# A change to a kernel

A Trainium2 kernel in raw Bass. Each change is traced through the code before it is run; then its result is given, and at the end why.

## The inputs

From the reference program:

~~~python
kernel_name = 'mk_seq_postln_d2_jaxref_r8_f0d519'
~~~

The reference program's inputs, by name, type and shape:

~~~text
L0_attn_x: float32 [4, 1024, 128]
L0_attn_in_proj_w: float32 [772, 128]
L0_attn_conv_w: float32 [512, 4]
L0_attn_conv_b: float32 [512]
L0_attn_dt_bias: float32 [4]
L0_attn_A_log: float32 [4]
L0_attn_D: float32 [4]
L0_attn_norm_w: float32 [256]
L0_attn_out_proj_w: float32 [128, 256]
L0_attn_gate_w: float32 [512, 128]
L0_attn_up_w: float32 [512, 128]
L0_attn_down_w: float32 [128, 512]
L0_attn_mixer_scale: float32 [128]
L0_attn_mlp_scale: float32 [128]
L0_ffn_W: float32 [8, 128, 128]
L0_ffn_b: float32 [8, 128]
L0_ffn_Wg: float32 [8, 128]
L0_ffn_bg: float32 [8]
L1_attn_ln_g: float32 [128]
L1_attn_ln_b: float32 [128]
L1_attn_w_qkv: float32 [128, 384]
L1_attn_b_qkv: float32 [384]
L1_attn_w_rel: float32 [8, 16]
L1_attn_w_out: float32 [128, 128]
L1_attn_b_out: float32 [128]
L1_ffn_w_gate: float32 [128, 8]
L1_ffn_c_fc: float32 [8, 128, 384]
L1_ffn_c_proj: float32 [8, 192, 128]
~~~

## The kernel

This version passes the check below. Parts that the changes do not touch are left out, as marked.

~~~python
from contextlib import ExitStack
import numpy as np
import concourse.bass as bass
from concourse import mybir
F32 = mybir.dt.float32
BF16 = mybir.dt.bfloat16
I32 = mybir.dt.int32
U32 = mybir.dt.uint32
ALU = mybir.AluOpType
ACT = mybir.ActivationFunctionType
AX = mybir.AxisListType
P = 128
D = 128
B = 4
L = 1024
NT = L // P
HALF = L // 2
HT = NT // 2
# ... lines 19 to 27 left out
TOPK = 2
HEADS = 16
HD = D // HEADS
QUAD = 4
HALVES = 2 * HEADS // QUAD
# ... lines 33 to 37 left out
OWN_ROWS = len(PARTS) * HD
SCORE_ROWS = 2 * OWN_ROWS
QUADS = HEADS // 4
SHIFT_PARTS = 2
LEAD = 6
PAIRS_IN_SUMS = {1: 2, 2: 3, 3: 4, 4: 5, 5: 6, 6: 7}
MAXIMA_IN_SUMS = {0: (0, 1), 2: (2,), 3: (3,), 4: (4,), 5: (5,), 6: (6,), 7: (7,)}
# ... lines 45 to 57 stand in the diff
RMS_EPS = float(np.finfo(np.float32).eps)
LN_EPS = 1e-5
EX_SLOTS = 3
FAR = float(1 << 20)
ROW = D + 2
# ... lines 63 to 65 left out
CONVOLVED = [i for i, (H, n) in enumerate(PROJECTED) if n < CONV_TILES]
N_PROJ = len(PROJECTED)
N_CONV = len(CONVOLVED)
EXPERT_BANKS = (6, 7), (4, 5), (6, 7), (6, 7), (6, 7), (4, 5), (6, 7), (5, 6)
# ... lines 70 to 85 left out
def position_tables():
# ... lines 87 to 93 left out
    rows = np.repeat(np.stack([key_direct, key_swapped]), HEADS, axis=1).astype(np.float32)
    return query.astype(np.float32), rows
def build(nc, t):
    with ExitStack() as ctx:
        def sb(name, shape, dt=F32):
            return ctx.enter_context(nc.sbuf_tensor(name, shape, dt))
        def dram(name, shape, dt=F32):
            return nc.dram_tensor(name, shape, dt, kind="Internal").ap()
        pos_q_rows = dram("pos_q_rows", [OWN_ROWS, L], BF16)
        pos_k_rows = dram("pos_k_rows", [OWN_ROWS, HEADS, L], BF16)
# ... lines 104 to 109 stand in the diff
        ident = sb("ident", [P, P])
        ident16 = sb("ident16", [P, P], BF16)
# ... lines 112 to 114 left out
        after = sb("after", [P, P])
# ... lines 116 to 142 left out
        b_v = sb("b_v", [P, D])
        w_proj = sb("w_proj", [P, D])
# ... lines 145 to 151 stand in the diff
        y1 = raw[:, 0:2, TAPS - 1:TAPS - 1 + L]
        xbc = M[:, 4108:8204].rearrange("p (f n) -> p f n", f=CONV_TILES)
# ... lines 154 to 161 left out
        AQ = M[0:SCORE_ROWS + SHIFT_PARTS, 0:8192].bitcast(BF16).rearrange("p (h n) -> p h n", h=HEADS)
        BK = M[0:SCORE_ROWS + SHIFT_PARTS, 8192:16384].bitcast(BF16).rearrange("p (h n) -> p h n", h=HEADS)
# ... lines 164 to 168 left out
        qrest = T[:, 1024:2048]
        qf = T[:, 6656:7680]
        kf = T[:, 7680:8704]
        krest = T[:, 8704:9728]
        q3 = T[:, 9728:11264].bitcast(BF16).rearrange("p (s n) -> p s n", s=3)
        k3 = T[:, 11264:12800].bitcast(BF16).rearrange("p (s n) -> p s n", s=3)
        vall = T[:, 12800:12800 + NT * VROW].rearrange("p (t n) -> p t n", t=NT)
        pos_tab = T[:, 0:2 * L].rearrange("p (s n) -> p s n", s=2)
        pos_q = T[:, 2 * L:2 * L + HD * L // P]
        pos_k = T[:, 3 * L:4 * L]
        rest_q = T[:, 4 * L:4 * L + HD * L // P]
        q_parts = k3[:, :, 0:HD * L // P]
# ... lines 181 to 188 stand in the diff
        x1 = sb("x1", [P, NT, D])
        xa = sb("xa", [P, NT, D])
        x2 = sb("x2", [P, NT, D])
        xn = sb("xn", [P, NT, D])
        xnT = sb("xnT", [P, L])
        o_num, o_den = x1[:].rearrange("p t d -> p (t d)"), xa[:].rearrange("p t d -> p (t d)")
# ... lines 195 to 199 left out
        mix_sq = sb("mix_sq", [P, NT])
        rstd_mix = sb("rstd_mix", [P, NT])
# ... lines 202 to 207 stand in the diff
        dtz = sb("dtz", [P, NT, SSM_HEADS])
        dtu = sb("dtu", [P, NT, SSM_HEADS])
# ... lines 210 to 262 left out
        ps = ctx.enter_context(nc.psum_tensor("ps", [P, 8, HALF], F32))
        def sem(name):
            return ctx.enter_context(nc.semaphore(name))
        S = type("Stages", (), {n: sem(n) for n in """
# ... lines 267 to 272 left out
            ln_var ln_rstd eps_added normed route_psum route_shift route_exp
            gsel_ready gT_psum gT_sb bias_psum experts_psum experts_used moe_added
# ... lines 275 to 286 stand in the diff
            sem(n) for n in "ex_tr ex_xT_ready ex_up ex_silu_ready ex_hid_ready ex_down ex_out_ready ex_ids_ready "
                            "all_scattered".split())
        ex_scattered = sem("ex_scattered0"), sem("ex_scattered1")
        res_loaded = [sem(f"res_loaded{b}") for b in range(B)]
        stored = sem("stored")
        fin_step, fin_summed, fin_var_ready, fin_rstd_ready, fin_shift_ready, fin_out, fin_half = (
# ... lines 293 to 299 stand in the diff
                self.eng, self.sem, self.n = eng, semaphore, 0
            def mark(self, ins):
                self.n += 1
                ins.then_inc(self.sem, 1)
                return self.n
            def wait(self, n):
                self.eng.wait_ge(self.sem, n)
            def link(self, ins):
                self.wait(self.mark(ins))
        def bank(i):
            return ps[:, i, :]
        def tiles4(i):
            return ps[:, i, :].rearrange("p (t d) -> p t d", t=HT)
        def per_tile(ap):
            return ap.unsqueeze(2).to_broadcast([P, ap.shape[1], D])
        def own(H):
            return slice(H * HT, (H + 1) * HT)
        def half(H):
            return slice(H * HALF, (H + 1) * HALF)
# ... lines 319 to 322 left out
        SB, STB = 0, 4
        def run_bank(N):
# ... lines 325 to 330 stand in the diff
        def mlp_bank(i):
            return 5 + (i + 2) % 3
# ... lines 333 to 361 left out
        def _(sp):
# ... lines 363 to 377 left out
            for n, (qp, kp) in enumerate(PARTS):
                sp.dma_start(pos_k_rows[HD * n:HD * n + HD].rearrange("d h n -> (d h) n"), q3[:, kp, :]).then_inc(S.pos_stored, 16)
            sp.wait_ge(S.zero_rows, 2)
            sp.dma_start(expert_in.rearrange("(p c) d -> p c d", p=P),
                         blank[:].unsqueeze(1).to_broadcast([P, E * CAPACITY // P, ROW])).then_inc(S.zero_filled, 16)
# ... lines 383 to 385 left out
            def store_rows(b):
# ... lines 387 to 398 left out
                sp.wait_ge(S.v_ready, 2 * b + 2)
                sp.dma_start(v_rows[b], vall.rearrange("p t n -> p (t n)")).then_inc(S.v_stored, 16)
            def rows_of_quad(b, g):
                heads = slice(QUAD * g, QUAD * g + QUAD)
                sp.dma_start(BK[0:OWN_ROWS, heads, :], k_rows[b, :, heads, :]).then_inc(rows_back[g], 16)
                sp.dma_start(AQ[0:OWN_ROWS, heads, :], q_rows[b, :, heads, :]).then_inc(rows_back[g], 16)
            def position_rows():
# ... lines 406 to 409 left out
                sp.dma_start(BK[SCORE_ROWS:SCORE_ROWS + SHIFT_PARTS].rearrange("p h (r n) -> p (h r) n", n=P),
                             ones16[0:SHIFT_PARTS].unsqueeze(1).to_broadcast([SHIFT_PARTS, HEADS * NT, P])).then_inc(S.pos_back, 16)
            def values_of(b):
                sp.dma_start(v_now[:, b % 2].rearrange("p t n -> p (t n)"), v_rows[b]).then_inc(v_back[b % 2], 16)
# ... lines 414 to 425 left out
            def shift_rows_back(N):
# ... lines 427 to 429 left out
                q, qh = (N % HALVES) // 2, N % 2
                sp.dma_start(AQ[SCORE_ROWS:SCORE_ROWS + SHIFT_PARTS, QUAD * q:QUAD * q + QUAD, qh * HALF:(qh + 1) * HALF],
                             shift_rows.rearrange("(s h q) n -> s h (q n)", s=SHIFT_PARTS, h=QUAD))\
                    .then_inc(S.shift_back, 16)
            def heads_move(N):
                b, n = N // HALVES, N % HALVES
# ... lines 436 to 447 stand in the diff
                    sp.wait_ge(S.rows_stored, ROW_STORES * B)
                    sp.wait_ge(S.v_stored, 16 * B)
                    for b in range(2):
                        values_of(b)
                if N % 2 == 0 and N >= 2:
                    b, g = (N - 2) // HALVES, ((N - 2) % HALVES) // 2
                    if b + 1 < B:
                        sp.wait_ge(S.st_psum, 32 * N)
                        rows_of_quad(b + 1, g)
                    if g == 0 and 1 <= b < B - 1:
                        sp.wait_ge(S.pv_done, NT * HALVES * b)
# ... lines 459 to 465 stand in the diff
                sp.dma_start(cproj[:, s], t["c_proj"][e].rearrange("(j p) n -> p j n", p=FFH)).then_inc(ex_loaded[s], 16)
# ... lines 467 to 469 left out
            sp.wait_ge(S.st_psum, 32 * B * HALVES)
# ... lines 471 to 485 left out
            for b in range(B):
# ... lines 487 to 489 left out
                else:
                    for H, done in enumerate(((fin_half, HT), (fin_out, NT * b + HT))):
                        sp.wait_ge(*done)
                        sp.dma_start(out_v[b][:, own(1 - H)], fin[:, b, own(1 - H)]).then_inc(stored, 16)
            sp.wait_ge(stored, 16 * (B + 1))
        @block.tensor
        def _(pe):
            def transposes(src, dst, done, n=HT):
                for i in range(n):
                    last = nc.tensor.transpose(tile(dst, i), src(i), ident[:])
                last.then_inc(done, 1)
            def tile(a, n):
                return a[:, n * P:(n + 1) * P]
# ... lines 503 to 510 left out
            def keep_clock(at, n):
                for _ in range(n):
                    mm(bank(at), ident16[:], ones16[:].unsqueeze(1).to_broadcast([P, HT, P]))
# ... lines 514 to 534 left out
            def project(b, i):
# ... lines 536 to 541 left out
                mm(bank(proj_bank(i)), tile(w_in, (n + 2) % 6), xinT[:, half(H)]).then_inc(S.proj_psum, 1)
# ... lines 543 to 619 left out
            def qkv(b):
                for i in range(2):
                    for H in range(2):
# ... lines 623 to 628 left out
                        mm(bank(((5, 7), (6, 5))[i][H]), tile(w_qkv, i), xnT[:, half(H)]).then_inc(S.qk_psum, 1)
# ... lines 630 to 640 left out
            def hidden(b, n):
# ... lines 642 to 648 left out
                mm(bank(mlp_bank(2 * n)), tile(w_gate, f), xnT[:, half(H)]).then_inc(S.mlp_psum, 1)
                if n >= 1:
                    pe.wait_ge(S.gate_silu, 2 * HID_TILES * b + n)
                mm(bank(mlp_bank(2 * n + 1)), tile(w_up, f), xnT[:, half(H)]).then_inc(S.mlp_psum, 1)
# ... lines 653 to 659 left out
            def rows_turned_moe(b):
                pe.wait_ge(S.hid_ready, 2 * HID_TILES * (b + 1))
                for H, to in enumerate((7, 5)):
                    pe.wait_ge(S.normed, 6 * b + H + 1)
                    if b >= 1:
                        pe.wait_ge(*((S.v_ready, 2 * b - 1), (S.k_ready, 2 * b))[H])
                    transposes(lambda i: x2[:, H * HT + i, :], bank(to), S.xT_psum)
            def route(to, w):
                for i in range(NT):
                    last = mm(bank(to)[:, E * i:E * i + E], tile(xnT, i), w[:])
                last.then_inc(S.route_psum, 1)
            def route0(b):
                pe.wait_ge(S.xnT_ready, turned("moe", b) + 2)
                pe.wait_ge(S.skip_sum, 2 * b + 2)
                if b >= 1:
                    pe.wait_ge(S.v_ready, 2 * b)
# ... lines 676 to 680 left out
            def expert_biases(b):
                pe.wait_ge(S.gT_sb, b + 1)
                for H in range(2):
                    mm(bank(4 + H), gT, b_exp[:, half(H)]).then_inc(S.bias_psum, 1)
# ... lines 685 to 696 left out
            def score_matmul(pair, kh):
                N, i = pair // 16, pair % 16
                b, n = N // HALVES, N % HALVES
                head, b0 = QUAD * (n // 2) + i // HT, SB + 2 * (i % 2)
# ... lines 701 to 704 left out
                q0 = (n % 2) * HALF + (i % HT) * P
# ... lines 706 to 794 left out
            def tbank():
                if tbank_turns[0]:
                    pe.wait_ge(S.tbank_free, tbank_turns[0])
                tbank_turns[0] += 1
            def evacuated(runs):
                if runs > 0:
                    pe.wait_ge(S.pv_evac, runs)
# ... lines 802 to 808 left out
            def weight_matmul(unit):
                N, u = unit // 32, unit % 32
                kt, head = u // QUAD, QUAD * ((N % HALVES) // 2) + u % QUAD
                if u == 0:
                    pe.wait_ge(S.shift_back, 16 * N + 16)
                if unit >= 2:
                    pe.wait_ge(S.p_ready, unit - 1)
                for c in range(COL_GROUPS):
                    k0 = kt * P + COLS * c
                    last = mm(bank(STB + unit % 2)[COLS * c:COLS * c + COLS], BK[:, head, k0:k0 + COLS], AQ[:, head, half(N % 2)])
                last.then_inc(S.st_psum, 1)
            def pv_burst(step, part):
                N, kt = step // NT, step % NT
                b, n = N // HALVES, N % HALVES
                if part == 0:
                    if kt == 0 and n == 0:
                        pe.wait_ge(v_back[b % 2], 16 * (b // 2) + 16)
                    if kt == 0:
                        pe.wait_ge(S.tbank_free, tbank_turns[0])
                        evacuated(N - 1)
# ... lines 829 to 838 stand in the diff
                    last.then_inc(S.pv_done, 1)
            def heads_projected(b, H, to):
                pe.wait_ge(S.heads_ready, 2 * b + H + 1)
                for i in range(HT):
                    for c in range(COL_GROUPS):
                        last = mm(tile(bank(to), i)[quadrant(c)], columns(tile(xnT, H * HT + i), c), w_proj[:])
                last.then_inc(S.proj_out, 1)
            def kept_turned(b, H, to):
                pe.wait_ge(S.normed, 6 * B + 2 * b + H + 1)
                transposes(lambda i: kept(b)[:, H * HT + i, :], bank(to), S.xT_psum)
            def route1(b, to):
# ... lines 850 to 853 left out
                last.then_inc(S.route_psum, 1)
# ... lines 855 to 861 left out
            def after_attention(b, n, kt):
                to = spare_bank(n)
# ... lines 864 to 880 left out
            pe.wait_ge(S.v_ready, 2 * B)
# ... lines 882 to 886 left out
            for step in range(NT * HALVES * B):
                N, kt = step // NT, step % NT
                b, n = N // HALVES, N % HALVES
                unit, pair = QUAD * step, 16 + LEAD + 2 * step
                for part in range(PV_PARTS):
                    if step >= BURST_LAG:
                        pv_burst(step - BURST_LAG, part)
                    weight_matmul(unit + 2 * part)
                    if part == 0 and kt == SHIFT_AT and N < B * HALVES - 1:
                        shift_transpose(N + 1)
                    if part == 0 and b >= 1:
                        after_attention(b - 1, n, kt)
                    if pair < 16 * HALVES * B:
                        score_pair(pair + part)
                    weight_matmul(unit + 2 * part + 1)
            for step in range(NT * HALVES * B - BURST_LAG, NT * HALVES * B):
                for part in range(PV_PARTS):
# ... lines 904 to 912 stand in the diff
            route1(B - 1, 4)
            rank_sums(B - 1, 5)
# ... lines 915 to 966 left out
        def _(act):
            def tile(a, n):
                return a[:, n * P:(n + 1) * P]
# ... lines 970 to 974 left out
            def xnT_free(kind, b):
# ... lines 976 to 983 left out
                elif kind == "moe":
                    act.wait_ge(S.route_psum, b + 1)
                    act.wait_ge(S.experts_psum, 2 * E * (b + 1))
                else:
                    act.wait_ge(S.route_psum, B + b + 1)
            def evac_T(kind, b, banks, **affine):
                xnT_free(kind, b)
                for H in range(2):
                    act.wait_ge(S.xT_psum, turned(kind, b) + H + 1)
                    func = ACT.Identity if affine else ACT.Copy
                    nc.scalar.activation(xnT[:, half(H)], bank(banks[H]), func, **affine).then_inc(S.xnT_ready, 1)
# ... lines 995 to 1008 left out
            def evac_input(b):
                if b >= 1:
                    act.wait_ge(S.proj_psum, N_PROJ * b)
                for H, at in enumerate((TRB, SEGB)):
                    act.wait_ge(S.in_T_psum, 2 * b + H + 1)
                    nc.scalar.activation(xinT[:, half(H)], bank(at), ACT.Copy).then_inc(S.in_T, 1)
# ... lines 1015 to 1026 left out
            def evac_projection(b, i):
                H, n = PROJECTED[i]
                lo = H * HALF
# ... lines 1030 to 1036 left out
                else:
                    nc.scalar.activation(zg[:, n - CONV_TILES, half(H)], bank(proj_bank(i)), ACT.Silu).then_inc(S.proj_used, 1)
            def tap(b, j):
# ... lines 1040 to 1047 left out
                nc.scalar.activation(xbc[:, f, half(H)], raw[:, f, H * HALF:(H + 1) * HALF], ACT.Identity,
                                     scale=conv_w[:, f, 0:1], bias=conv_b[:, f:f + 1]).then_inc(S.tap0, 1)
            def silu_conv(b, j):
                H, f = PROJECTED[CONVOLVED[j]]
                act.wait_ge(S.conv_done, N_CONV * b + j + 1)
                nc.scalar.activation(xbc[:, f, half(H)], xbc[:, f, half(H)], ACT.Silu).then_inc(S.xbc_ready, 1)
            def evac_queries(b):
                for H in range(2):
                    act.wait_ge(S.qk_psum, 4 * b + H + 1)
                    nc.scalar.activation(qf[:, half(H)], bank((5, 7)[H]), ACT.Identity,
                                         scale=float(HD) ** -0.5, bias=b_q[:]).then_inc(S.q_ready, 1)
            def cut_part(b, s):
# ... lines 1060 to 1064 left out
                nc.scalar.activation(q3[:, s, :], qf if s == 0 else qrest, ACT.Copy).then_inc(S.q_part, 1)
                act.wait_ge(*((S.k_ready, 2 * b + 2) if s == 0 else (S.k_rest, 2 * b + s)))
                nc.scalar.activation(k3[:, s, :], kf if s == 0 else krest, ACT.Copy).then_inc(S.k_part, 1)
# ... lines 1068 to 1075 left out
            def evac_gates(b):
                act.wait_ge(S.gT_psum, b + 1)
                nc.scalar.activation(gT, bank(5)[0:NT * E, 0:P], ACT.Copy).then_inc(S.gT_sb, 1)
            def chunk_copy(b, c):
# ... lines 1080 to 1085 left out
                nc.scalar.activation(btok[:, c % 2], bank(TRB)[:, 2 * P:3 * P], ACT.Copy).then_inc(S.btok_ready, 1)
# ... lines 1087 to 1171 left out
                    gated_squares(m, HT - 1)
                    mixed_squares(m, 0)
# ... lines 1174 to 1180 stand in the diff
                act.wait_ge(S.proj_out, 2 * b + H + 1)
                nc.scalar.activation(xnT[:, half(H)], bank(at), ACT.Copy).then_inc(S.xnT_ready, 1)
            def row_copies(b, k):
# ... lines 1184 to 1186 left out
                nc.scalar.activation(xrow[:, :, k, 0:D], kept(b), ACT.Copy).then_inc(S.x3_kept, 1)
            def after_attention(b, n, u):
                if n == 3 and u in (19, 31):
# ... lines 1190 to 1192 left out
                    act.sem_inc(S.tbank_free, 1)
# ... lines 1194 to 1199 left out
            for unit in range(32 * HALVES * B):
                N, u = unit // 32, unit % 32
                b, n = N // HALVES, N % HALVES
                act.wait_ge(S.st_psum, unit + 1)
                step = unit // QUAD
                if unit % QUAD == 0 and step >= PROB_SETS:
                    act.wait_ge(S.pv_done, step + 1 - PROB_SETS)
                nc.scalar.activation(prob[:, QUAD * (step % PROB_SETS) + unit % QUAD, :], bank(STB + unit % 2), ACT.Exp)\
                    .then_inc(S.p_ready, 1)
                if u == EVAC_PV_AT and N > 0:
                    evac_pv(N - 1)
# ... lines 1211 to 1216 stand in the diff
                row_copies(B - 1, k)
            route_exp(2 * B - 1)
            table_of(ACT.Silu, 0)
            def evac_rows(e):
# ... lines 1221 to 1223 left out
                nc.scalar.activation(ex_xT[:, e % 2], bank(7 * (e % 2)), ACT.Copy).then_inc(ex_xT_ready, 1)
# ... lines 1225 to 1239 left out
            for b in range(B):
                act.wait_ge(fin_shift_ready, b + 1)
                for i in range(NT if b < B - 1 else HT):
                    nc.scalar.activation(fin[:, b, i, :], tile(bank(SUM_BANKS[2 * b + i // HT]), i % HT), ACT.Identity,
                                         scale=fin_rstd[:, b % 2, i:i + 1],
                                         bias=fin_shift[:, b % 2, i:i + 1]).then_inc(fin_out, 1)
        @block.gpsimd
        def _(pool):
            g = nc.gpsimd
            pool_c = [0]
            def const(ins):
                pool_c[0] += 1
                ins.then_inc(S.consts, 1)
# ... lines 1253 to 1314 left out
            for m, p, q in SLOTS:
# ... lines 1316 to 1321 left out
                if m == 0:
                    g.memset(vall, 1.0).then_inc(S.v_blank, 1)
# ... lines 1324 to 1354 left out
            def bias_rows(b):
                pool.wait_ge(S.normed, 6 * b + 6)
                g.tensor_tensor(kept(b), kept(b), b_proj[:].unsqueeze(1).to_broadcast([P, NT, D]), ALU.add).then_inc(S.res_bias, 1)
# ... lines 1358 to 1364 stand in the diff
                    pool.wait_ge(S.scattered, 16 * NT * TOPK * b)
                g.tensor_scalar(xrow[:, :, k, D:D + 1], idsf[:, :, k:k + 1], float(L * TOPK * b), None, ALU.add)\
# ... lines 1367 to 1380 left out
            def normalised(b, H):
                nth = 6 * B + 2 * b + H
                pool.wait_ge(S.ln_rstd, nth + 1)
                for i in range(H * HT, (H + 1) * HT):
                    row = kept(b)[:, i, :]
                    ins = g.tensor_scalar(row, row, mv[:, 0, i, 0:1], rstd[:, 0, i:i + 1], ALU.subtract, ALU.mult)
                    if i % HT == HT - 1:
                        ins.then_inc(S.normed, 1)
                    else:
                        mine.mark(ins)
            def row_copies(b, k):
                pool.wait_ge(S.normed, 6 * B + 2 * b + 2)
                mine.wait(mine.n)
                g.tensor_copy(xrow[:, :, k, 0:D], kept(b)).then_inc(S.x3_kept, 1)
# ... lines 1395 to 1397 left out
            def places(b):
# ... lines 1399 to 1412 left out
                for k in range(TOPK):
                    last = mine.mark(g.tensor_scalar(slotf[:, k], idxf[:, :, k], float(CAPACITY), None, ALU.mult))
# ... lines 1415 to 1418 left out
                mine.mark(g.tensor_copy(xrow[:, :, :, D + 1], top8[:, :, 0:TOPK]))
# ... lines 1420 to 1422 left out
                cut_rest(B - 1, s)
            pool.wait_ge(S.w_late, LATE_LOADED)
# ... lines 1425 to 1430 stand in the diff
                    for H in range(2):
                        heads_scaled(b, H)
# ... lines 1433 to 1460 left out
        def _(dve):
# ... lines 1462 to 1485 left out
            def late_preparations():
                dve.wait_ge(S.w_late, LATE_LOADED)
                v.tensor_scalar(b_q[:], b_q[:], float(HD) ** -0.5, None, ALU.mult).then_inc(S.late_ready, 1)
# ... lines 1489 to 1515 left out
            def normalise(src, dst, H, kind, nth):
                dve.wait_ge(S.ln_rstd, nth + 1)
                for i in range(H * HT, (H + 1) * HT):
                    ins = v.tensor_scalar(dst[:, i, :], src[:, i, :], mv[:, kind, i, 0:1], rstd[:, kind, i:i + 1],
                                          ALU.subtract, ALU.mult)
                    if i % HT == HT - 1:
                        ins.then_inc(S.normed, 1)
                    else:
                        mine.mark(ins)
            def route_logits(nth, at, bias):
                dve.wait_ge(S.route_psum, nth + 1)
                src = bank(at)[:, 0:NT * E].rearrange("p (t e) -> p t e", t=NT)
                if bias is not None:
                    v.tensor_tensor(lg[:], src, bias[:].unsqueeze(1).to_broadcast([P, NT, E]), ALU.add).then_inc(S.route_shift, 1)
# ... lines 1530 to 1532 left out
            def route_shift(nth):
                mine.link(v.tensor_reduce(red[:], lg[:], AX.X, ALU.max))
                v.tensor_tensor(lg[:], lg[:], red[:].unsqueeze(2).to_broadcast([P, NT, E]), ALU.subtract).then_inc(S.route_shift, 1)
# ... lines 1536 to 1582 left out
            def convolve(b, j):
                H, f = PROJECTED[CONVOLVED[j]]
                dve.wait_ge(S.tap0, N_CONV * b + j + 1)
                lo = H * HALF
                out = xbc[:, f, lo:lo + HALF]
                for k in range(1, TAPS):
                    ins = v.scalar_tensor_tensor(out, raw[:, f, lo + k:lo + k + HALF], conv_w[:, f, k:k + 1], out,
# ... lines 1590 to 1592 left out
                    else:
                        ins.then_inc(S.conv_done, 1)
# ... lines 1595 to 1615 left out
            def chunk_scaled(b, c):
# ... lines 1617 to 1623 left out
                v.tensor_tensor(ytok[:, c % 2], bank(STUB)[:, D_INNER:2 * D_INNER].rearrange("p (h d) -> p h d", h=SSM_HEADS),
                                decay[:, 2, c].unsqueeze(2).to_broadcast([P, SSM_HEADS, SSM_DIM]), ALU.mult).then_inc(S.yt_ready, 1)
            def gate(b, pair):
# ... lines 1627 to 1631 left out
                cols = slice(2 * P * pair, 2 * P * pair + 2 * P)
# ... lines 1633 to 1636 left out
                v.tensor_tensor(zg[:, :, cols], zg[:, :, cols], y1[:, :, cols], ALU.mult).then_inc(S.gated, 1)
            def mix_variance(b, H):
                dve.wait_ge(S.mix_psum, 2 * b + H + 1)
                v.tensor_copy(mix_sq[:, own(H)], bank(STUB)[:, H * HT:H * HT + HT]).then_inc(S.mix_var, 1)
            def mix_norm(b, H):
# ... lines 1642 to 1645 left out
                for i in range(HT):
                    n = H * HT + i
                    ins = v.scalar_tensor_tensor(x1[:, n, :], tiles4(MIX_BANK[H])[:, i, :], rstd_mix[:, n:n + 1],
# ... lines 1649 to 1651 left out
                    else:
                        ins.then_inc(S.x1_ready, 1)
            def rms_apply(b, H):
# ... lines 1655 to 1657 left out
                v.tensor_tensor(x1n[:, own(H), :], x1[:, own(H), :], per_tile(rstd3[:, own(H)]), ALU.mult).then_inc(S.xn3, 1)
            def hidden(b, n):
# ... lines 1660 to 1664 left out
                v.tensor_tensor(hidT[:, f, half(H)], silu_g[:, n % 2], bank(mlp_bank(2 * n + 1)), ALU.mult).then_inc(S.hid_ready, 1)
# ... lines 1666 to 1670 left out
            def skip_sum(b, H):
                dve.wait_ge(S.res_sum, b + 1)
                dve.wait_ge(S.down_psum, 2 * b + H + 1)
                v.tensor_tensor(xa[:, own(H), :], xa[:, own(H), :], tiles4(5 + H), ALU.add).then_inc(S.skip_sum, 1)
# ... lines 1675 to 1682 left out
            def bias_added(b):
                dve.wait_ge(S.experts_used, 2 * E * b + 8)
                for H in range(2):
                    dve.wait_ge(S.bias_psum, 2 * b + H + 1)
                    v.tensor_tensor(x2[:, own(H), :], x2[:, own(H), :], tiles4(4 + H), ALU.add).then_inc(S.moe_added, 1)
            def experts_scaled(b, k):
# ... lines 1689 to 1698 left out
                for e in range(HT):
                    for w in range(2):
# ... lines 1701 to 1703 left out
                        ins = v.scalar_tensor_tensor(x2[:, i, :], tiles4(EXPERT_BANKS[k][w])[:, e, :],
# ... lines 1705 to 1708 left out
                        else:
                            ins.then_inc(S.experts_used, 1)
# ... lines 1711 to 1724 left out
            def evac_keys(b, H):
                dve.wait_ge(S.qk_psum, 4 * b + 2 + H + 1)
                v.tensor_scalar(kf[:, half(H)], bank((6, 5)[H]), b_k[:], None, ALU.add).then_inc(S.k_ready, 1)
            def evac_values(b, H):
                dve.wait_ge(S.v_psum, 2 * b + H + 1)
# ... lines 1730 to 1744 stand in the diff
                    dve.wait_ge(S.down_psum, 2 * min(b + 2, B))
                if s == 1:
# ... lines 1747 to 1864 left out
            def evac_shift(N):
                dve.wait_ge(S.shiftT_psum, N + 1)
                if N > 0:
                    dve.wait_ge(S.shift_stored, 16 * N)
                v.tensor_copy(shiftT[:], bank(run_bank(N))[0:SHIFT_PARTS * 16, 0:P // 2].bitcast(BF16)).then_inc(S.shiftT_sb, 1)
# ... lines 1870 to 1883 stand in the diff
                mine.link(v.tensor_tensor(kept(b)[:, own(H), :], kept(b)[:, own(H), :], tiles4(at), ALU.add))
            def ranked(b, at):
                dve.wait_ge(S.rank_psum, b + 1)
                mine.mark(v.tensor_copy(ranks[:].rearrange("p t e -> p (t e)"), bank(at)[:, 0:NT * E]))
                mine.link(v.tensor_copy(counts[:].rearrange("p t e -> p (t e)"), bank(at)[:, NT * E:2 * NT * E]))
# ... lines 1889 to 1905 left out
            def places_end(b):
                for k in range(TOPK):
                    last = mine.mark(v.scalar_tensor_tensor(slotf[:, k], idxf[:, :, k], float(CAPACITY), posk[:, k],
                                                            ALU.mult, ALU.add))
                last = mine.mark(v.tensor_scalar(fark[:], okk[:], -FAR, FAR, ALU.mult, ALU.add))
                mine.wait(last)
                if b >= 1:
                    dve.wait_ge(S.scattered, 16 * NT * TOPK * b)
                mine.link(v.tensor_copy(xrow[:, :, :, D + 1], top8[:, :, 0:TOPK]))
# ... lines 1915 to 1922 stand in the diff
                if n in (1, 2) and i == 13:
                    moments(kept(b), range(HT * (n - 1), HT * (n - 1) + 2))
# ... lines 1925 to 1928 left out
                if n == 4 and i == 9:
                    route_logits(B + b, at, None)
                    dve.sem_inc(S.tbank_free, 1)
# ... lines 1932 to 1945 left out
                if n == 6 and i == 9:
                    ranked(b, at)
                    dve.sem_inc(S.ranked, 1)
                    dve.sem_inc(S.tbank_free, 1)
            for pair in range(16 + LEAD + 16 * HALVES * B):
                if EARLY_PAIRS <= pair < 16 * HALVES * B:
# ... lines 1952 to 1955 left out
                    evac_shift(0)
                if pair >= 16 + LEAD:
# ... lines 1958 to 1971 stand in the diff
                statistics(kept(B - 1), H, 0)
            for H in range(2):
# ... lines 1974 to 2026 left out
def kernel(**inputs):
# ... lines 2028 to 2030 left out
    query, key = position_tables()
# ... lines 2032 to 2063 left out
~~~

## The check

Each version is built for the chip and then run in the instruction-level simulator with its race detector on. The run must end, and the outputs must be finite and agree with the reference within bounds. A version can fail by a data race, a semaphore race, a deadlock, NaN or inf, wrong values, a read of memory that it has not written, or a refusal by the build. The simulator fills memory that was never written with NaN and refuses most reads of bytes that still belong to an earlier tile.

## Change 1, to the kernel above

~~~diff
--- before.py
+++ after.py
@@ -45,13 +45,15 @@
 EARLY_PAIRS = 11
 SHIFT_AT = 6
 EVAC_SHIFT_AT = 11
-INVERSE_AT = 10, 12
+INVERSE_AT = 5, 7
 COLS = 32
 COL_GROUPS = P // COLS
 PV_PARTS = 2
 PV_COLS = HALF // PV_PARTS
-VPAIR = 3 * HD
-VROW = VPAIR * HEADS // 2
+VSTEP = HD + 1
+VROW = VSTEP * HEADS
+DEN_COLS = 64
+LAST_ROWS = QUAD * HD
 PROB_SETS = 4
 BURST_LAG = 2
 EVAC_PV_AT = QUAD * BURST_LAG - 1
@@ -104,6 +106,8 @@
         q_rows = dram("q_rows", [B, OWN_ROWS, HEADS, L], BF16)
         k_rows = dram("k_rows", [B, OWN_ROWS, HEADS, L], BF16)
         v_rows = dram("v_rows", [B, P, NT * VROW])
+        head_sums = dram("head_sums", [2, QUADS, P, HALF])
+        den_rows = [dram(f"den_rows{H}", [P, DEN_COLS]) for H in range(2)]
         shift_rows = dram("shift_rows", [SHIFT_PARTS * 16, P], BF16)
         expert_in = dram("expert_in", [E * CAPACITY, ROW])
         expert_out = dram("expert_out", [TOPK * B * L, D])
@@ -145,7 +149,7 @@
         b_proj = sb("b_proj", [P, D])
         rel_own = sb("rel_own", [P, 1])
         rel_other = sb("rel_other", [P, 1])
-        M_COLS, T_COLS = 16396, 14336
+        M_COLS, T_COLS = 16396, 13952
         space = sb("space", [P, M_COLS + T_COLS])
         M, T = space[:, 0:M_COLS], space[:, M_COLS:M_COLS + T_COLS]
         raw = M[:, 0:4108].rearrange("p (f n) -> p f n", f=CONV_TILES)
@@ -181,8 +185,9 @@
         rest_k = T[:, 5 * L:6 * L]
         prob = T[:, 0:8192].rearrange("p (s n) -> p s n", s=PROB_SETS * QUAD)
         v_now = T[:, 8192:8192 + 2 * NT * VROW].rearrange("p (s t n) -> p s t n", s=2, t=NT)
-        pv_sb = T[:, 11264:11776]
-        xrow = T[:, 11776:11776 + NT * TOPK * ROW].rearrange("p (t k d) -> p t k d", t=NT, k=TOPK)
+        den_c = T[:, 10496:10496 + 2 * DEN_COLS]
+        pv_sb = T[:, 10864:11376]
+        xrow = T[:, 11376:11376 + NT * TOPK * ROW].rearrange("p (t k d) -> p t k d", t=NT, k=TOPK)
         x3_all = sb("x3_all", [P, B * NT, D])
         fill = sb("fill", [P, E])
         xin = sb("xin", [P, 2, NT, D])
@@ -202,6 +207,7 @@
         ss = sb("ss", [P, NT])
         rstd3 = sb("rstd3", [P, NT])
         warm = sb("warm", [P, 2])
+        o_rec = sb("o_rec", [P, HT, QUAD])
         smax = sb("smax", [P, 2, 16])
         shift16 = sb("shift16", [P, SHIFT_PARTS, 16], BF16)
         shiftT = sb("shiftT", [SHIFT_PARTS * 16, P], BF16)
@@ -275,12 +281,12 @@
             qk_psum v_psum q_ready k_ready q_part k_part q_rest k_rest v_ready rows_stored v_stored dve_step
             pos_back rows_back0 rows_back1 rows_back2 rows_back3 v_back0 v_back1
             s_psum s_max shift_hi shift_cut shiftT_psum shiftT_sb shift_stored shift_back
-            st_psum p_ready pv_done pv_evac heads_moved0 heads_moved1 den_inverse heads_ready tbank_free
+            st_psum p_ready pv_done pv_evac sums_stored heads_moved den_loaded den_inverse den_spread heads_ready last_heads_step tbank_free
             proj_out res_bias x3_kept pick16_ready rank_psum slot_ready row_ids rows_leaving scattered rows_out picked ranked pool_step
             """.split()})
         x_loaded = [sem(f"x_loaded{s}") for s in range(2)]
         v_back = S.v_back0, S.v_back1
-        heads_moved = S.heads_moved0, S.heads_moved1
+        LAST_TURNED, LAST_RECIP, LAST_READY, LAST_BACK, LAST_IN = range(1, 6)
         rows_back = S.rows_back0, S.rows_back1, S.rows_back2, S.rows_back3
         ex_loaded = [sem(f"ex_loaded{s}") for s in range(EX_SLOTS)]
         ex_tr, ex_xT_ready, ex_up, ex_silu_ready, ex_hid_ready, ex_down, ex_out_ready, ex_ids_ready, all_scattered = (
@@ -293,7 +299,6 @@
             sem(n) for n in "fin_step fin_summed fin_var_ready fin_rstd_ready fin_shift_ready fin_out fin_half".split())
         SUM_BANKS = 0, 7, 1, 2, 3, 4, 5, 6
         N_CONSTS = 18
-        MOVED = 2 * QUAD * 16
         N_LATE = 4
         class Steps:
             def __init__(self, eng, semaphore):
@@ -325,6 +330,13 @@
             return 6 + N % 2
         def spare_bank(n):
             return 6 + (n + 1) % 2
+        def sums_stored(N):
+            return 16 * (N + 1 + sum(at < N for at in inverted_after.values()))
+        inverted_after = {(b, H): HALVES * b + HALVES - 2 + H for b in range(B) for H in range(2)}
+        inverted_after[B - 1, 1] = HALVES * B - 3
+        inverse_turn = {bH: i for i, bH in enumerate(sorted(inverted_after, key=inverted_after.get))}
+        def inverted(b, H):
+            return P if (b, H) != (B - 1, 1) else P - LAST_ROWS
         MIX_BANK = OUTB, YB
         def proj_bank(i):
             return OUTB if i % 2 == 0 else YB
@@ -436,12 +448,27 @@
                 q, qh = n // 2, n % 2
                 sp.wait_ge(S.pv_evac, N + 1)
                 if b >= 1:
-                    sp.wait_ge(S.heads_ready, 2 * b)
-                for g in range(QUAD):
-                    f = HD * (QUAD * q + g)
-                    for i, to in enumerate((o_num, o_den) if g % 2 == 0 else (o_den, o_num)):
-                        sp.dma_start(to[f:f + HD, half(qh)], pv_sb[COLS * g + HD * i:COLS * g + HD * i + HD, :])\
-                            .then_inc(heads_moved[qh], 16)
+                    sp.wait_ge(S.heads_ready, 2 * b - 1 + qh)
+                sp.dma_start(head_sums[qh, q], pv_sb[:]).then_inc(S.sums_stored, 16)
+                sp.wait_ge(S.sums_stored, sums_stored(N))
+                if N > 0:
+                    sp.wait_ge(S.heads_moved, 16 * N)
+                rows = head_sums[qh, q].rearrange("(g r) n -> g r n", r=COLS)
+                sp.dma_start(o_num[QUAD * HD * q:QUAD * HD * (q + 1), half(qh)], rows[:, 0:HD, :]).then_inc(S.heads_moved, 16)
+            def denominators_gathered(b, H):
+                rows = slice(0, inverted(b, H))
+                heads = head_sums[H].rearrange("q (g r) n -> (q g) r n", r=COLS)[0:inverted(b, H) // HD, HD, :]
+                sp.dma_start(den_c[rows, DEN_COLS * H:DEN_COLS * (H + 1)], heads.rearrange("h (r n) -> h r n", n=DEN_COLS))\
+                    .then_inc(S.den_loaded, 16)
+            def denominators_spread(b, H):
+                rows = slice(0, inverted(b, H))
+                sp.wait_ge(S.den_inverse, PV_PARTS * (inverse_turn[b, H] + 1))
+                sp.dma_start(den_rows[H][rows], den_c[rows, DEN_COLS * H:DEN_COLS * (H + 1)]).then_inc(S.sums_stored, 16)
+                sp.wait_ge(S.sums_stored, sums_stored(inverted_after[b, H]) + 16)
+                if inverse_turn[b, H] > 0:
+                    sp.wait_ge(S.den_spread, 16 * inverse_turn[b, H])
+                heads = den_rows[H][rows].rearrange("(h r) n -> h (r n)", r=HD).unsqueeze(1)
+                sp.dma_start(o_den[rows, half(H)], heads.to_broadcast([inverted(b, H) // HD, HD, HALF])).then_inc(S.den_spread, 16)
             for N in range(B * HALVES):
                 shift_rows_back(N)
                 if N == 0:
@@ -459,7 +486,10 @@
                         values_of(b + 1)
                 if N >= 1:
                     heads_move(N - 1)
-            heads_move(B * HALVES - 1)
+                for (b, H), at in inverted_after.items():
+                    if at == N - 1:
+                        denominators_gathered(b, H)
+                        denominators_spread(b, H)
             def expert_weights(e):
                 s = e % EX_SLOTS
                 sp.dma_start(cfc[:, s], t["c_fc"][e]).then_inc(ex_loaded[s], 16)
@@ -829,10 +859,9 @@
                     pe.wait_ge(S.p_ready, QUAD * step + QUAD)
                 q0 = part * PV_COLS
                 for g in range(QUAD):
-                    head = QUAD * (n // 2) + g
-                    lo = VPAIR * (head // 2) + HD * (head % 2)
-                    last = nc.tensor.matmul(bank(run_bank(N))[COLS * g:COLS * g + 2 * HD, q0:q0 + PV_COLS],
-                                            v_now[:, b % 2, kt, lo:lo + 2 * HD],
+                    lo = VSTEP * (QUAD * (n // 2) + g)
+                    last = nc.tensor.matmul(bank(run_bank(N))[COLS * g:COLS * g + VSTEP, q0:q0 + PV_COLS],
+                                            v_now[:, b % 2, kt, lo:lo + VSTEP],
                                             prob[:, QUAD * (kt % PROB_SETS) + g, q0:q0 + PV_COLS],
                                             start=kt == 0 and part == 0, stop=kt == NT - 1, skip_group_check=True)
                 if part == PV_PARTS - 1:
@@ -904,9 +933,13 @@
                     pv_burst(step, part)
             pe.wait_ge(S.s_max, 16 * HALVES * B)
             pe.wait_ge(S.p_ready, 32 * HALVES * B)
-            keep_clock(5, 16)
-            for H in range(2):
-                heads_projected(B - 1, H, 2 + H)
+            heads_projected(B - 1, 0, 2)
+            evacuated(HALVES * B)
+            transposes(lambda i: tile(pv_sb, i), bank(run_bank(HALVES * B - 1)), S.last_heads_step)
+            pe.wait_ge(S.last_heads_step, LAST_READY)
+            transposes(lambda i: x2[:, i, :], bank(1), S.last_heads_step)
+            pe.wait_ge(S.last_heads_step, LAST_IN)
+            heads_projected(B - 1, 1, 3)
             keep_clock(5, 16)
             for H in range(2):
                 kept_turned(B - 1, H, H)
@@ -1174,7 +1207,7 @@
             def evac_pv(N):
                 act.wait_ge(S.pv_done, NT * (N + 1))
                 if N > 0:
-                    act.wait_ge(heads_moved[(N - 1) % 2], MOVED * ((N - 1) // 2 + 1))
+                    act.wait_ge(S.sums_stored, sums_stored(N - 1))
                 nc.scalar.activation(pv_sb[:], bank(run_bank(N)), ACT.Copy).then_inc(S.pv_evac, 1)
             def evac_kept(b, H, at):
                 act.wait_ge(S.xT_psum, turned("post", b) + H + 1)
@@ -1211,6 +1244,9 @@
                 if b >= 1:
                     after_attention(b - 1, n, u)
             evac_pv(HALVES * B - 1)
+            act.wait_ge(S.route_psum, 2 * B - 1)
+            act.wait_ge(S.last_heads_step, LAST_BACK)
+            nc.scalar.activation(xnT[P - LAST_ROWS:P, half(1)], bank(1)[P - LAST_ROWS:P], ACT.Copy).then_inc(S.last_heads_step, 1)
             for H in range(2):
                 evac_kept(B - 1, H, H)
             for k in range(TOPK):
@@ -1358,7 +1394,8 @@
             def heads_scaled(b, H):
                 if H == 0:
                     pool.wait_ge(*((S.route_psum, B + b) if b >= 1 else (S.v_psum, 2 * B)))
-                pool.wait_ge(S.den_inverse, 4 * b + 2 * H + 2)
+                pool.wait_ge(S.heads_moved, 16 * (inverted_after[b, H] + 1))
+                pool.wait_ge(S.den_spread, 16 * (inverse_turn[b, H] + 1))
                 g.tensor_tensor(xnT[:, half(H)], o_num[:, half(H)], o_den[:, half(H)], ALU.mult).then_inc(S.heads_ready, 1)
             def row_numbers(b, k):
                 if b >= 1:
@@ -1425,6 +1462,7 @@
             pool.wait_ge(S.v_stored, 16 * B)
             for b in range(B):
                 bias_rows(b)
+            for b in range(B):
                 for k in range(TOPK):
                     row_numbers(b, k)
                 if b + 1 < B:
@@ -1730,15 +1768,10 @@
                 dve.wait_ge(S.v_blank, 1)
                 if b >= 1:
                     dve.wait_ge(S.v_stored, 16 * b)
-                for odd in range(2):
-                    out = vall[:, own(H)].rearrange("p t (h n) -> p t h n", n=VPAIR)[:, :, :, 2 * HD * odd:2 * HD * odd + HD]
-                    heads = tiles4((7, 6)[H]).rearrange("p t (h o d) -> p t h o d", o=2, d=HD)[:, :, :, odd, :]
-                    bias = b_v[:].rearrange("p (h o d) -> p h o d", o=2, d=HD)[:, :, odd, :]
-                    ins = v.tensor_tensor(out, heads, bias.unsqueeze(1).to_broadcast([P, HT, HEADS // 2, HD]), ALU.add)
-                    if odd:
-                        ins.then_inc(S.v_ready, 1)
-                    else:
-                        mine.mark(ins)
+                out = vall[:, own(H)].rearrange("p t (h d) -> p t h d", h=HEADS)[:, :, :, 0:HD]
+                v.tensor_tensor(out, tiles4((7, 6)[H]).rearrange("p t (h d) -> p t h d", h=HEADS),
+                                b_v[:].rearrange("p (h d) -> p h d", h=HEADS).unsqueeze(1)
+                                .to_broadcast([P, HT, HEADS, HD]), ALU.add).then_inc(S.v_ready, 1)
             def cut_rest(b, s):
                 dve.wait_ge(S.q_part, 3 * b + s + 1)
                 if s == 0:
@@ -1870,14 +1903,26 @@
                 dve.wait_ge(S.shiftT_sb, N + 1)
                 dve.sem_inc(S.tbank_free, 1)
             def inverse(b, H, part):
-                dve.wait_ge(heads_moved[H], QUADS * MOVED * (b + 1))
-                cols = slice(H * HALF + part * PV_COLS, H * HALF + (part + 1) * PV_COLS)
-                v.reciprocal(o_den[:, cols], o_den[:, cols]).then_inc(S.den_inverse, 1)
+                rows, n = slice(0, inverted(b, H)), DEN_COLS // PV_PARTS
+                dve.wait_ge(S.den_loaded, 16 * (inverse_turn[b, H] + 1))
+                cols = slice(H * DEN_COLS + part * n, H * DEN_COLS + (part + 1) * n)
+                v.reciprocal(den_c[rows, cols], den_c[rows, cols]).then_inc(S.den_inverse, 1)
             def heads_scaled(b, H):
                 if H == 0:
                     dve.wait_ge(S.route_psum, B + b)
-                dve.wait_ge(S.den_inverse, 4 * b + 2 * H + 2)
-                v.tensor_tensor(xnT[:, half(H)], o_num[:, half(H)], o_den[:, half(H)], ALU.mult).then_inc(S.heads_ready, 1)
+                rows = slice(0, inverted(b, H))
+                dve.wait_ge(S.heads_moved, 16 * (inverted_after[b, H] + 1))
+                dve.wait_ge(S.den_spread, 16 * (inverse_turn[b, H] + 1))
+                v.tensor_tensor(xnT[rows, half(H)], o_num[rows, half(H)], o_den[rows, half(H)], ALU.mult).then_inc(S.heads_ready, 1)
+            def last_heads():
+                N = HALVES * B - 1
+                dve.wait_ge(S.last_heads_step, LAST_TURNED)
+                o4 = bank(run_bank(N)).rearrange("p (t h d) -> p t h d", t=HT, h=QUAD)
+                v.reciprocal(o_rec[:], o4[:, :, :, HD]).then_inc(S.last_heads_step, 1)
+                dve.wait_ge(S.last_heads_step, LAST_RECIP)
+                out = x2[:, 0:HT, P - LAST_ROWS:P].rearrange("p t (h d) -> p t h d", h=QUAD)
+                v.tensor_tensor(out, o4[:, :, :, 0:HD], o_rec[:].unsqueeze(3).to_broadcast([P, HT, QUAD, HD]),
+                                ALU.mult).then_inc(S.last_heads_step, 1)
             def heads_added(b, H, at):
                 dve.wait_ge(S.proj_out, 2 * b + H + 1)
                 dve.wait_ge(S.res_bias, b + 1)
@@ -1915,8 +1960,6 @@
                 v.tensor_tensor(slot[:], slotf[:], fark[:], ALU.add).then_inc(S.slot_ready, 1)
             def after_attention(b, n, i):
                 at = spare_bank(n)
-                if n == 0 and i in INVERSE_AT:
-                    inverse(b, 1, INVERSE_AT.index(i))
                 if n in (1, 2) and i == 9:
                     heads_added(b, n - 1, at)
                     dve.sem_inc(S.tbank_free, 1)
@@ -1958,14 +2001,14 @@
                     N, i = (pair - 16 - LEAD) // 16, (pair - 16 - LEAD) % 16
                     if i == EVAC_SHIFT_AT and N < HALVES * B - 1:
                         evac_shift(N + 1)
-                    if N % HALVES == HALVES - 1 and i in INVERSE_AT:
-                        inverse(N // HALVES, 0, INVERSE_AT.index(i))
+                    for (b, H), at in inverted_after.items():
+                        if at == N - 1 and i in INVERSE_AT:
+                            inverse(b, H, INVERSE_AT.index(i))
                     if N >= HALVES:
                         after_attention(N // HALVES - 1, N % HALVES, i)
-            heads_scaled(B - 1, 0)
-            for part in range(PV_PARTS):
-                inverse(B - 1, 1, part)
-            heads_scaled(B - 1, 1)
+            for H in range(2):
+                heads_scaled(B - 1, H)
+            last_heads()
             dve.wait_ge(S.slot_ready, B - 1)
             for H in range(2):
                 heads_added(B - 1, H, 2 + H)
~~~

### Trace

1. Hunks in order.
- Constants: `INVERSE_AT` 5, 7; `VROW` 192 to 9·16 = 144; `DEN_COLS` 64; `LAST_ROWS` 32.
- New DRAM `head_sums`, `den_rows`; `T_COLS` 13952; new `den_c`, moved `pv_sb`, `xrow`; new `o_rec`.
- Semaphores: one `heads_moved`; new `sums_stored`, `den_loaded`, `den_spread`, `last_heads_step`.
- Helpers `sums_stored(N)`, `inverted_after`, `inverse_turn`, `inverted`.
- SP: `heads_move` goes through DRAM; gather and spread added; final `heads_move(31)` removed.
- PE: PV matmul writes 9 rows per head; new tail with two transpose groups, first `keep_clock` removed.
- ACT: `evac_pv` wait; new copy into `xnT[96:128]`.
- POOL: `heads_scaled` waits; `bias_rows` loop split off.
- DVE: `evac_values`, `inverse`, `heads_scaled`, `last_heads`.

2. Space. `vall` is T 12800..13952 (8·144 = 1152), equal to `T_COLS`. `v_now` is 8192..10496, `den_c` 10496..10624, `pv_sb` 10864..11376, `xrow` 11376..13456. These four are disjoint. `space` shrinks by 1536 bytes per partition and `o_rec` adds 64.

3. Helper values, with B = 4 and HALVES = 8. `inverted_after`: (0,0)=6, (0,1)=7, (1,0)=14, (1,1)=15, (2,0)=22, (2,1)=23, (3,0)=30, (3,1)=29. Turns 0..5 follow in that order, (3,1)=6, (3,0)=7.

4. `sums_stored` count. SP runs `heads_move(M)` at N = M+1, then the spread for `at == M`. Stores up to M: M+1 head stores plus spreads with `at < M`, which matches the formula. M=0: 16. M=6: 112, spread waits 128. M=7: 16·(8+1) = 144. M=30: 16·(31+7) = 608, spread 624. SP waits for the full value after each store, so only one DMA is in flight on it. ACT waits `sums_stored(N - 1)`; can the spread's increment meet that value? The spread is issued only after SP has itself seen that value, so it cannot.

5. `heads_moved`, `den_spread`, `den_loaded`. Each `o_num` DMA is issued after `sp.wait_ge(S.heads_moved, 16 * N)`; each spread after `den_spread >= 16·turn`. Each gather follows the previous turn's `den_inverse` wait, which lies behind DVE's `den_loaded` wait. One in flight each, so no wait is met by mixed increments.

6. DRAM reuse. The store to `head_sums[qh, q]` at run M overwrites what the `o_num` DMA of run M−8 and the gather of batch b−1 read. SP has seen `heads_moved >= 16(M−1)` and that turn's `den_inverse`. `den_rows[H]` is rewritten at turn t; its last reader is turn t−2 in general, covered by the `den_spread` wait of turn t−1. For (3,1), turn 6, the last reader is turn 5, (2,1), and the store is issued before the wait `den_spread >= 96`. `heads_move(25)` waits `heads_ready >= 2·3 − 1 + 1 = 6`, which follows POOL's wait `den_spread >= 96`; that closes it. `den_c` half H: the gather overwrites it after SP waited for the store that read it.

7. `o_num` and `o_den` half `qh` are overwritten after `heads_ready >= 2b − 1 + qh`, the increment of `heads_scaled(b−1, qh)`, the reader of that half.

8. Deadlock? (0,0): SP at N=7 waits `pv_evac >= 7` (ACT unit 7 of run 7), gathers, then waits `den_inverse >= 2`, given by DVE at N=7, i=5, 7. `shift_rows_back(7)` was issued earlier in that iteration, so run 7 proceeds; `evac_shift(8)` comes at i=11, after both inverses. (0,1): SP at N=8 issues `rows_of_quad` before `heads_move(7)`. `heads_move(8)` at N=9 needs `heads_ready >= 1`, from the spread at N=7; `heads_move(9)` at N=10 needs 2, from the spread at N=8. POOL reaches `heads_scaled` after four `bias_rows`, whose `normed >= 24` precedes attention, since post-attention counts start at `6 * B`. The waits in `score_pair` and PE's `after_attention` are left out. No cycle shows in the printed lines.

9. What `evac_pv` reads. The copy `pv_sb[:] <- bank(run_bank(N))` takes all 128 partitions. Matmuls now write rows 32g..32g+8; before, 32g..32g+15. Are rows 32g+9..32g+31 unwritten? Banks 6 and 7 are written over all 128 partitions earlier, by `qkv` (`bank(((5, 7), (6, 5))[i][H])`), so the rows hold stale data. `shift_transpose` leaves bf16 pairs there; its lines are left out. A bf16 pair read as fp32 takes its exponent from the upper bf16, finite when the shift is finite. The moves read only rows 0:8 and row 8 of each group.

10. New tail transposes read all of `pv_sb`, stale rows included. They land in columns d ≥ 9 of `o4`, and `last_heads` reads `HD` and `0:HD` only. Shape: 512 = 4·4·32. Output goes to bank 7 after `evacuated(32)`. Steps: PE 1, reciprocal 2, multiply 3, PE 4, ACT 5; each waits the previous value.

11. `x2` in the tail. DVE writes `x2[:, 0:4, 96:128]`; the earlier users of `x2` belong to the pre-attention phase, and PE's reads precede the attention matmuls that DVE waits on. PE transposes the whole tiles into bank 1; columns 0:96 hold earlier finite values. Bank 1 is a score bank, freed by `pe.wait_ge(S.s_max, 512)`. ACT copies partitions 96:128, a quadrant start.

12. `xnT` in the tail. DVE's `heads_scaled(3, 1)` writes rows 0:96 of half 1, ACT rows 96:128: disjoint. ACT's write waits `route_psum >= 7`, after `route1(2)`, the last reader. `heads_projected(3, 0, 2)` waits `heads_ready >= 7`, `(3, 1, 3)` waits 8 and `LAST_IN`. POOL's six increments precede DVE's through `route_psum >= 7`. `kept_turned(3, 1, 1)` rewrites bank 1 after `LAST_IN`.

13. Removed waits. `heads_move(31)` carried `pv_evac >= 32` on SP. The expert weight loads that follow wait `st_psum >= 1024`; the memory of `cfc` and `cproj` and lines 471 to 485 are left out. `keep_clock(5, 16)` carried no wait. Bank 2 is written behind the same `s_max` wait.

14. Values. `vall` holds 1.0 at column 8 of each head from the memset, so PSUM row 32g+8 is the denominator. Gather: head (q g) row 8, 512 = 8×64, lands on partitions 8h..8h+7; the spread regroups `(h r) n -> h (r n)` to 512 and broadcasts over 8 rows. For (3,1): 12 heads from runs 25, 27, 29, and `heads_moved >= 480`. For (3,0): 496 is reached by `heads_move(30)`. `den_c` lies inside old `q3` (9728..11264), whose row stores SP awaited through `rows_stored` at N=0.

15. Legality. The regrouped and broadcast patterns are on the DRAM side, with a contiguous last dimension; the Trainium skill, "DMA: Bandwidth & Descriptors", allows a source to repeat. `last_heads` has one PSUM tensor input per instruction, which the Trainium skill, "PSUM — Partial Sum Buffer", sets as the limit. The three SBUF operands of `heads_scaled` start at partition 0.

16. Weighing. No printed line gives a certain fault. The riskiest new access is the `den_rows[1]` store at turn 6, closed by `heads_ready >= 6` in `heads_move(25)`. The largest remaining possibility is a race from the `pv_evac >= 32` wait lost in step 13, then a cycle through unseen waits. The version is expected to pass.

Verdict before the run: it passes the check (chance of passing: 72 in 100).

### Result

The version passed the check. It also gave the right result on a Trainium2 chip.

## Why change 1 passed

A near version failed with a semaphore race:

~~~text
SemaphoreRace: DVE (I-24362) waits for semaphore $209 den_loaded >= 112, which can be met by SP (I-591) (incremented it to 112) and also by SP (I-592) (incremented it to 128): on hardware the wait may pass after either.
~~~

From that version to this one (the hunks that bear on the fault; 4 others are left out):

~~~diff
--- before.py
+++ after.py
@@ -332,7 +332,8 @@
             return 6 + (n + 1) % 2
         def sums_stored(N):
-            return 16 * (N + 1 + 2 * (N // HALVES) + (N % HALVES == HALVES - 1))
-        def half_moved(b, H):
-            return 16 * (HALVES * b + (HALVES - 1 + H if (b, H) != (B - 1, 1) else HALVES - 2))
+            return 16 * (N + 1 + sum(at < N for at in inverted_after.values()))
+        inverted_after = {(b, H): HALVES * b + HALVES - 2 + H for b in range(B) for H in range(2)}
+        inverted_after[B - 1, 1] = HALVES * B - 3
+        inverse_turn = {bH: i for i, bH in enumerate(sorted(inverted_after, key=inverted_after.get))}
         def inverted(b, H):
             return P if (b, H) != (B - 1, 1) else P - LAST_ROWS
@@ -462,9 +463,9 @@
             def denominators_spread(b, H):
                 rows = slice(0, inverted(b, H))
-                sp.wait_ge(S.den_inverse, 4 * b + 2 * H + 2)
+                sp.wait_ge(S.den_inverse, PV_PARTS * (inverse_turn[b, H] + 1))
                 sp.dma_start(den_rows[H][rows], den_c[rows, DEN_COLS * H:DEN_COLS * (H + 1)]).then_inc(S.sums_stored, 16)
-                sp.wait_ge(S.sums_stored, sums_stored(min(HALVES * b + HALVES - 2 + H, HALVES * B - 2)) + (32 if (b, H) == (B - 1, 1) else 16))
-                if b + H > 0:
-                    sp.wait_ge(S.den_spread, 16 * (2 * b + H))
+                sp.wait_ge(S.sums_stored, sums_stored(inverted_after[b, H]) + 16)
+                if inverse_turn[b, H] > 0:
+                    sp.wait_ge(S.den_spread, 16 * inverse_turn[b, H])
                 heads = den_rows[H][rows].rearrange("(h r) n -> h (r n)", r=HD).unsqueeze(1)
                 sp.dma_start(o_den[rows, half(H)], heads.to_broadcast([inverted(b, H) // HD, HD, HALF])).then_inc(S.den_spread, 16)
@@ -486,11 +487,8 @@
                 if N >= 1:
                     heads_move(N - 1)
-                if N >= HALVES - 1 and N % HALVES in (HALVES - 1, 0):
-                    b, H = (N - 1) // HALVES, (N - 1) % 2
-                    denominators_gathered(b, H)
-                    if N == HALVES * B - 1:
-                        denominators_gathered(b, 1)
-                    denominators_spread(b, H)
-            denominators_spread(B - 1, 1)
+                for (b, H), at in inverted_after.items():
+                    if at == N - 1:
+                        denominators_gathered(b, H)
+                        denominators_spread(b, H)
             def expert_weights(e):
                 s = e % EX_SLOTS
@@ -1907,5 +1905,5 @@
             def inverse(b, H, part):
                 rows, n = slice(0, inverted(b, H)), DEN_COLS // PV_PARTS
-                dve.wait_ge(S.den_loaded, 16 * (2 * b + H + 1))
+                dve.wait_ge(S.den_loaded, 16 * (inverse_turn[b, H] + 1))
                 cols = slice(H * DEN_COLS + part * n, H * DEN_COLS + (part + 1) * n)
                 v.reciprocal(den_c[rows, cols], den_c[rows, cols]).then_inc(S.den_inverse, 1)
~~~

The place that broke was `den_loaded`, which all eight gathers share. In the near version, at `N == HALVES * B - 1`, SP issued `denominators_gathered(b, H)` for (3,0) and at once `denominators_gathered(b, 1)`, with no wait between them. DVE waited `16 * (2 * b + H + 1)` = 112 for (3,0). The message reports that wait: 112 "can be met by SP (I-591)" and "also by SP (I-592)", the seventh and eighth gathers by count: six gathers precede them, so these two take the count to 112 and 128.

The rule comes from the message, and the Trainium skill, "DMA: Bandwidth & Descriptors", agrees: with two DMAs in flight on one semaphore, engine completions of the later one can fill the count before the earlier has landed. The reciprocal could then read stale `den_c` on a chip (not run).

This version sets `inverted_after[B - 1, 1] = HALVES * B - 3` = 29, so (3,1) is gathered at N = 30 as turn 6 and (3,0) at N = 31 as turn 7. Each gather is followed by `denominators_spread`, which opens with `sp.wait_ge(S.den_inverse, PV_PARTS * (inverse_turn[b, H] + 1))`. For turn 6 that is 14, reached only after DVE passed `den_loaded >= 112` and ran both reciprocals. The gather that raises the count to 128 is issued after that wait.

The trace in hindsight. Step 5 decided it: each gather follows the previous turn's `den_inverse` wait, which lies behind DVE's `den_loaded` wait, the exact order the near version lacked. Step 9 overstated one point: only the DMAs out of `head_sums` keep to rows 0:8 and row 8 of each group, while the store `sp.dma_start(head_sums[qh, q], pv_sb[:])` in `heads_move` reads all 128 rows, stale ones included. Step 8 rested on left-out waits in `score_pair` and PE's `after_attention`; step 9 on the left-out `shift_transpose` and an assumed finite shift; step 11 on unprinted users of `x2`; step 13 on the unprinted placement of `cfc` and `cproj`. The run settles these for the checker: it ended, the outputs agreed, and no race was reported from the dropped `pv_evac >= 32` wait. Step 16 ranked the `den_rows[1]` store as riskiest; the near version broke on `den_loaded`.

To carry over. When a change puts several DMAs on one counting semaphore and special-cases the last loop trips, list the DMAs in issue order for those trips. Check, for each count that some wait names, that the issuing engine has a wait, direct or through the consumer, on that count before it issues a DMA that raises the semaphore past it.
